# A change to a kernel

A Trainium2 kernel in raw Bass. Each change is traced through the code before it is run; then its result is given, and at the end why.

## The inputs

From the reference program:

~~~python
kernel_name = 'mk_cond_seq_d2_seqx_r4_5a461b'
~~~

The reference program's inputs, by name, type and shape:

~~~text
x: float32 [2, 1024, 256]
itok_B_0_7: int32 [2]
condB_safetyscore: float32 [2]
L0_cond_Wi: float32 [8, 256, 1024]
L0_cond_bi: float32 [8, 1024]
L0_cond_Wo: float32 [8, 1024, 256]
L0_cond_bo: float32 [8, 256]
L0_cond_gamma: float32 [8, 256]
L0_cond_beta: float32 [8, 256]
L1_cond_U: float32 [256, 32]
L1_cond_V: float32 [256, 32]
L1_cond_safety_bias: float32 [256]
L1_cond_gate_w1: float32 [64, 256]
L1_cond_gate_b1: float32 [64]
L1_cond_gate_w2: float32 [1, 64]
L1_cond_gate_b2: float32 [1]
L1_cond_resp_w: float32 [256, 32]
L1_cond_resp_b: float32 [256]
~~~

## The kernel

This version passes the check below. Parts that the changes do not touch are left out, as marked.

~~~python
from contextlib import ExitStack
import concourse.bass as bass
from concourse import mybir
P = 128
F32 = mybir.dt.float32
F32R = mybir.dt.float32r
I32 = mybir.dt.int32
ALU = mybir.AluOpType
ACT = mybir.ActivationFunctionType
AX_X = mybir.AxisListType.X
B, S, H = 2, 1024, 256
E, F = 8, 1024
R = 32
GH = 64
BT = 512
NB = B * S // BT
BPS = NB // B
TB = BT // P
TPS = S // P
NT = B * TPS
KH = H // P
NI = F // P
WC = 4
UPB = 3
HFS = 5
GROUPS = tuple((b * TB, TB) for b in range(NB - 1)) + ((NT - 4, 2), (NT - 2, 2))
PROJ_ORDER = (0, 1, 3, 2, 4)
RESP_ORDER = (0, 2, 4, 6, NT - 4, NT - 8, NT - 6, NT - 2)
LN_EPS = 1e-12
GS_EPS = 1e-8
def cond_seq_kernel(nc, x, itok, score, Wi, bi, Wo, bo, gamma, beta, U, V, safety_bias,
                    gate_w1, gate_b1, gate_w2, gate_b2, resp_w, resp_b, out):
    x_v = x.rearrange("b (n p) h -> p (b n) h", p=P)
    out_v = out.rearrange("b (n p) h -> p (b n) h", p=P)
    Wi_rows = Wi.rearrange("e h i -> (e h) i")
    Wo_rows = Wo.rearrange("e i h -> (e i) h")
    bi_rows = bi.rearrange("e (a p) -> (e a) p", p=P)
    with ExitStack() as ctx:
        def sb(name, shape, dt=F32):
            return ctx.enter_context(nc.sbuf_tensor(name, shape, dt))
        def bank(name):
            return ctx.enter_context(nc.psum_tensor(name, [P, 512], F32))
        def sem(name):
            return ctx.enter_context(nc.semaphore(name))
        xr = sb("xr", [P, NT, H])
        xT_hi = sb("xT_hi", [P, 2, KH, BT], F32R)
        xT_lo = sb("xT_lo", [P, 2, KH, BT], F32R)
        wi_raw = sb("wi_raw", [P, KH, F])
        wo_raw = sb("wo_raw", [P, NI, H])
        wi_hi = sb("wi_hi", [P, B, KH, F], F32R)
        wi_lo = sb("wi_lo", [P, B, KH, F], F32R)
        wo_hi = sb("wo_hi", [P, B, NI, H], F32R)
        wo_lo = sb("wo_lo", [P, B, NI, H], F32R)
        hf = sb("hf", [P, HFS, BT])
        h_hi = sb("h_hi", [P, NI, BT], F32R)
        h_lo = sb("h_lo", [P, NI, BT], F32R)
        hsT = sb("hsT", [P, NB, KH, BT])
        hs_sum = sb("hs_sum", [P, len(GROUPS), KH])
        bo2 = sb("bo2", [2, B, H])
        bo_hi2 = sb("bo_hi2", [2, B, H], F32R)
        bo_mov = sb("bo_mov", [P, B, H], F32R)
        bo_sta = sb("bo_sta", [P, P], F32R)
        bo_sgn = sb("bo_sgn", [2, 1])
        gb = sb("gb", [P, B, 2, H])
        bi_sb = sb("bi_sb", [B * NI, P])
        biT = sb("biT", [P, B * NI])
        bn6 = sb("bn6", [P, NT, 6])
        mv = sb("mv", [P, NT, 2])
        ve = sb("ve", [P, NT])
        rstd = sb("rstd", [P, NT])
        idx = sb("idx", [1, B], I32)
        ident = sb("ident", [P, P])
# ... lines 73 to 76 left out
        UV = sb("UV", [P, 2, KH, R])
        rw = sb("rw", [P, KH, R])
        UT = sb("UT", [R, H])
# ... lines 80 to 82 left out
        gram = sb("gram", [2 * R, R])
        gs = sb("gs", [2 * R, 2 * R])
# ... lines 85 to 106 left out
        row_t = sb("row_t", [P, 2])
        proj = sb("proj", [P, NT * P], F32R)
        w1_sb = sb("w1_sb", [GH, H])
        w1T = sb("w1T", [P, KH, GH])
        b1c = sb("b1c", [GH, 1])
        w2c = sb("w2c", [GH, 1])
        w2rep = sb("w2rep", [GH, P])
        b2c = sb("b2c", [P, 1])
        b2h = sb("b2h", [P, 1])
        sc_sb = sb("sc_sb", [P, B])
        mod_t = sb("mod_t", [P, B])
        mod_s = sb("mod_s", [P, B])
        h1 = sb("h1", [GH, B])
        act_t = sb("act_t", [P, B])
        act_s = sb("act_s", [P, B])
        strength = sb("strength", [P, B])
        up = [bank(f"up{i}") for i in range(UPB)]
        dn = [bank(f"dn{i}") for i in range(2)]
        tp = [bank(f"tp{i}") for i in range(2)]
        misc = bank("misc")
        idx_in = sem("idx_in")
        x_in = [sem(f"x_in{i}") for i in range(NB)]
        wi_in = [sem(f"wi_in{i}") for i in range(WC + 1)]
        wo_in = [sem(f"wo_in{i}") for i in range(B)]
        bi_in = sem("bi_in")
        bo_in = sem("bo_in")
        rows_in = [sem(f"rows_in{i}") for i in range(B)]
        uv_in = sem("uv_in")
        rw_in = sem("rw_in")
        gate_in = sem("gate_in")
        bias_in = sem("bias_in")
        out_done = sem("out_done")
        consts = sem("consts")
        gram_pe = sem("gram_pe")
        setup_pe = sem("setup_pe")
        setup_act = sem("setup_act")
        weights_done = sem("weights_done")
        rows_act = sem("rows_act")
# ... lines 145 to 147 left out
        tx_hi = sem("tx_hi")
        tx_lo = sem("tx_lo")
        th_done = sem("th_done")
        th_out = sem("th_out")
        wi0_hi = sem("wi0_hi")
        wi0_lo = sem("wi0_lo")
        wo0_hi = sem("wo0_hi")
        wo0_lo = sem("wo0_lo")
        w1_hi = sem("w1_hi")
        wi1_lo = sem("wi1_lo")
        wo1_lo = sem("wo1_lo")
        up_done = sem("up_done")
        gelu_done = sem("gelu_done")
        hlo_done = sem("hlo_done")
        down_done = sem("down_done")
        r_done = sem("r_done")
        bo_done = sem("bo_done")
        bn_done = sem("bn_done")
        mv_done = sem("mv_done")
        stat_done = sem("stat_done")
        rstd_done = sem("rstd_done")
        y_done = sem("y_done")
        hs_done = sem("hs_done")
        key_done = sem("key_done")
        row_done = sem("row_done")
        f_done = sem("f_done")
# ... lines 174 to 182 left out
        z_done = sem("z_done")
        g_act = sem("g_act")
        str_done = sem("str_done")
        sum_pe = sem("sum_pe")
        sum_dve = sem("sum_dve")
        fin_pe = sem("fin_pe")
        fin_dve = sem("fin_dve")
        fin_act = sem("fin_act")
        fin_pool = sem("fin_pool")
        dve_seq = sem("dve_seq")
        pool_seq = sem("pool_seq")
        block = ctx.enter_context(nc.Block())
        WCUT = F // WC
        KCUT = NI // WC
        resp_banks = [up[2], misc, up[2], misc, up[2], dn[0], dn[1], tp[1]]
        POOL_PAIR = len(RESP_ORDER) - 2
        sum_banks = [tp[1], dn[1]]
        WARM = 9
        GS_UNITS = ((0, 2, 4, 7), (1, 3, 5, 7), (1, 3, 5, 7), (0, 2, 4, 6))
        gs_places = [(0, "start", 0)]
        for blk in range(NB):
            gs_places += [(blk, "up", it) for it in GS_UNITS[blk]]
            gs_places += [(blk, "turn", 0)] + [(blk, "down", t) for t in range(TB)]
        gs_at = {place: i for i, place in enumerate(gs_places) if i < R}
        def wi_cut(t, b, c):
            return t[:, b, :, c * WCUT:(c + 1) * WCUT]
        def wo_cut(t, b, c):
            return t[:, b, c * KCUT:(c + 1) * KCUT, :]
        @block.sync
        def _(sp):
            sp.dma_start(idx[:], itok.rearrange("(a n) -> a n", a=1)).then_inc(idx_in, 16)
            sp.dma_start(xr[:, 0:TB, :], x_v[:, 0:TB, :]).then_inc(x_in[0], 16)
            sp.dma_start(UV[:, 0, :, :], U.rearrange("(k p) r -> p k r", p=P)).then_inc(uv_in, 16)
            sp.wait_ge(idx_in, 16)
            e = [sp.value_load(idx[0:1, 0:1], min_val=0, max_val=E - 1)]
            def wi_of(b):
                return Wi_rows[bass.ds(e[b] * H, H), :].rearrange("(k p) i -> p k i", p=P)
            def wo_of(b):
                return Wo_rows[bass.ds(e[b] * F, F), :].rearrange("(k p) h -> p k h", p=P)
            def rows_of(b):
                for j, src in enumerate((gamma, beta)):
                    sp.dma_start(gb[:, b, j, :],
                                 src[bass.ds(e[b], 1), :].to_broadcast([P, H])).then_inc(rows_in[b], 16)
            for c in range(WC):
                cut = slice(c * WCUT, (c + 1) * WCUT)
                sp.dma_start(wi_raw[:, :, cut], wi_of(0)[:, :, cut]).then_inc(wi_in[c], 16)
                if c == 0:
                    e += [sp.value_load(idx[0:1, b:b + 1], min_val=0, max_val=E - 1) for b in range(1, B)]
# ... lines 231 to 236 left out
            rows_of(0)
            sp.dma_start(xr[:, TB:2 * TB, :], x_v[:, TB:2 * TB, :]).then_inc(x_in[1], 16)
            sp.dma_start(w1_sb[:], gate_w1).then_inc(gate_in, 16)
            sp.dma_start(b1c[:], gate_b1.rearrange("(n a) -> n a", a=1)).then_inc(gate_in, 16)
# ... lines 241 to 258 left out
            for j, d in enumerate(RESP_ORDER):
                if j == POOL_PAIR:
                    sp.wait_ge(fin_pool, 1)
                else:
                    sp.wait_ge(fin_dve, j + 1 - (j > POOL_PAIR))
                sp.dma_start(out_v[:, d:d + 2, :], xr[:, d:d + 2, :]).then_inc(out_done, 16)
            n = 16 * len(RESP_ORDER)
            sp.wait_ge(out_done, n)
        @block.gpsimd
        def _(pool):
            g = nc.gpsimd
            count = {}
            def finish(ins, done=pool_seq):
                count[done.name] = count.get(done.name, 0) + 1
                ins.then_inc(done, 1)
                pool.wait_ge(done, count[done.name])
# ... lines 275 to 287 left out
            def gs_factor(i):
                pool.wait_ge(row_done, i + 1)
                d = gs_row[:, i % 2, i:i + 1]
                last = i == R - 1
                finish(g.tensor_tensor(gs_n[:, i:i + 1], d, half_pos[0:2 * R, :], ALU.pow))
                finish(g.tensor_scalar(gs_ne[:, i:i + 1], gs_n[:, i:i + 1], GS_EPS, None, ALU.add),
                       norms_in if last else pool_seq)
                if not last:
                    finish(g.tensor_tensor(gs_f[:, i:i + 1], gs_ne[:, i:i + 1], neg_two[0:2 * R, :],
                                           ALU.pow), f_done)
            def inv_std(d):
                pool.wait_ge(stat_done, d + 1)
                finish(g.tensor_tensor(rstd[:, d:d + 1], ve[:, d:d + 1], half_neg[:], ALU.pow), rstd_done)
            def gs_next(blk, phase, n):
                i = gs_at.get((blk, phase, n), R)
                if i + 1 < R:
                    gs_factor(i + 1)
# ... lines 305 to 317 left out
            pool.wait_ge(fin_act, 1)
            finish(g.tensor_tensor(xr[:, d:d + 2, :], scaled[:], xr[:, d:d + 2, :], ALU.add), fin_pool)
        @block.scalar
        def _(act):
            act.wait_ge(consts, 1)
            nc.scalar.activation(act_t[:, 0:1], ident[:, 0:1], ACT.Gelu)
            act.dma_start(UV[:, 1, :, :], V.rearrange("(k p) r -> p k r", p=P)).then_inc(uv_in, 16)
            def tx_evac(blk, k):
                act.wait_ge(tx_done, KH * blk + k + 1)
                nc.scalar.activation(xT_hi[:, blk % 2, k, :], tp[k][:], ACT.Copy).then_inc(tx_hi, 1)
            def th_evac(g):
                d, n = GROUPS[g]
                blk, t = divmod(d, TB)
                o = hsT[:, blk, :, t * P:(t + n) * P]
                if g == len(GROUPS) - 1:
                    act.wait_ge(th_done, KH * g + 1)
                    nc.scalar.activation(o, tp[0][:, 0:KH * n * P].rearrange("p (k t) -> p k t", k=KH),
                                         ACT.Copy).then_inc(th_out, 1)
                    return
                for k in range(KH):
                    act.wait_ge(th_done, KH * g + k + 1)
                    nc.scalar.activation(o[:, k, :], tp[k][:, 0:n * P], ACT.Copy,
                                         accum_out=hs_sum[:, g, k:k + 1]).then_inc(th_out, 1)
            def gelu(u):
                blk, it = divmod(u, NI)
                b = blk // BPS
                act.wait_ge(up_done, u + 1)
                if u >= HFS:
                    act.wait_ge(hlo_done, u - HFS + 1)
                bias = biT[:, b * NI + it:b * NI + it + 1]
                nc.scalar.activation(hf[:, u % HFS, :], up[u % UPB][:], ACT.Gelu, bias=bias)
                nc.scalar.activation(h_hi[:, it, :], up[u % UPB][:], ACT.Gelu, bias=bias)\
                  .then_inc(gelu_done, 1)
            def w1_part(n):
                m, c = divmod(n, WC)
                if m == 0:
                    act.wait_ge(wi_in[WC], 16)
                    o, raw = wi_cut(wi_hi, 1, c), wi_raw[:, :, c * WCUT:(c + 1) * WCUT]
                else:
                    act.wait_ge(wo_in[1], 16)
                    o, raw = wo_cut(wo_hi, 1, c), wo_raw[:, c * KCUT:(c + 1) * KCUT, :]
                nc.scalar.activation(o, raw, ACT.Copy).then_inc(w1_hi, 1)
            def proj_hi(j):
                d, n = GROUPS[PROJ_ORDER[j]]
                act.wait_ge(pj_done, j + 1)
                nc.scalar.activation(proj[0:96, d * P:(d + n) * P], up[j % 2][0:96, 0:n * P],
                                     ACT.Copy).then_inc(pj_hi, 1)
            def gate_relu(b):
                act.wait_ge(z_done, 2 * b + 1)
                nc.scalar.activation(h1[:, b:b + 1], misc[0:GH, 4:5], ACT.Relu, bias=b1c[:],
                                     scale=1.0 / S).then_inc(g_act, 1)
            def gate_tanh(b):
                act.wait_ge(z_done, 2 * b + 2)
                nc.scalar.activation(act_t[:, b:b + 1], misc[:, 8:9], ACT.Tanh, bias=b2h[:],
                                     scale=0.5).then_inc(g_act, 1)
            def w0_part(c):
                act.wait_ge(wi_in[c], 16)
                nc.scalar.activation(wi_cut(wi_hi, 0, c), wi_raw[:, :, c * WCUT:(c + 1) * WCUT],
                                     ACT.Copy).then_inc(wi0_hi, 1)
# ... lines 377 to 379 left out
            w0_part(1)
            act.wait_ge(setup_pe, 1)
            nc.scalar.activation(biT[:], misc[:, 0:B * NI], ACT.Copy).then_inc(setup_act, 1)
            w0_part(2)
            act.wait_ge(setup_act, 1)
            for blk in range(NB):
                for it in range(NI):
# ... lines 387 to 395 left out
                if blk == 0:
                    act.wait_ge(gate_in, 80)
                    nc.scalar.activation(mod_t[:], sc_sb[:], ACT.Tanh, scale=0.5).then_inc(gate_act, 1)
                    act.wait_ge(setup_pe, 2)
                    nc.scalar.activation(w1T[:].rearrange("p k n -> p (k n)"), misc[:, 0:KH * GH],
                                         ACT.Copy).then_inc(setup_act, 1)
                    act.wait_ge(setup_pe, 3)
                    nc.scalar.activation(UT[:], misc[0:R, 0:H], ACT.Copy)
                    nc.scalar.activation(rwT[:], misc[0:R, H:2 * H], ACT.Copy).then_inc(setup_act, 1)
                if blk == 1:
                    act.wait_ge(weights_done, 1)
                    for i in range(NB):
                        last = nc.scalar.activation(proj[96:P, i * BT:(i + 1) * BT],
# ... lines 409 to 414 left out
                if blk == 2:
                    act.wait_ge(gate_dve, 1)
                    gate_relu(0)
                    gate_tanh(0)
# ... lines 419 to 424 left out
            gate_tanh(1)
            act.wait_ge(fin_pe, POOL_PAIR + 1)
            act.wait_ge(str_done, 2)
            nc.scalar.activation(scaled[:].rearrange("p t h -> p (t h)"), resp_banks[POOL_PAIR][:],
                                 ACT.Copy, scale=strength[:, 1:2]).then_inc(fin_act, 1)
            proj_hi(4)
        @block.vector
        def _(dve):
            v = nc.vector
            seq = [0]
            def link(ins):
                seq[0] += 1
                ins.then_inc(dve_seq, 1)
                dve.wait_ge(dve_seq, seq[0])
            def tx_rest(blk, k):
                dve.wait_ge(tx_hi, KH * blk + k + 1)
                v.tensor_tensor(xT_lo[:, blk % 2, k, :], tp[k][:],
                                xT_hi[:, blk % 2, k, :].bitcast(F32), ALU.subtract).then_inc(tx_lo, 1)
            def wi_rest(b, c, done):
                v.tensor_tensor(wi_cut(wi_lo, b, c), wi_raw[:, :, c * WCUT:(c + 1) * WCUT],
                                wi_cut(wi_hi, b, c).bitcast(F32), ALU.subtract).then_inc(done, 1)
            def wo_rest(b, c, done):
                v.tensor_tensor(wo_cut(wo_lo, b, c), wo_raw[:, c * KCUT:(c + 1) * KCUT, :],
                                wo_cut(wo_hi, b, c).bitcast(F32), ALU.subtract).then_inc(done, 1)
            def w1_rest(n):
                m, c = divmod(n, WC)
                dve.wait_ge(w1_hi, n + 1)
                (wi_rest, wo_rest)[m](1, c, (wi1_lo, wo1_lo)[m])
            def gs_spread(i):
                if i < R:
                    if i > 0:
                        dve.wait_ge(gsu_done, i)
                    v.stream_shuffle(gs_row[:, i % 2, i:], gs[:, i:], [i] * R).then_inc(row_done, 1)
            def gs_outer(i):
                if i + 1 < R:
                    dve.wait_ge(row_done, i + 1)
                    v.tensor_scalar(gs_t[:], gs_row[:, i % 2, i + 1:R + i + 1], gs[:, i:i + 1],
                                    mask[:, i:i + 1], ALU.mult, ALU.mult).then_inc(key_done, 1)
            def gs_eliminate(i):
                if i + 1 < R:
                    cols = slice(i + 1, R + i + 1)
                    dve.wait_ge(f_done, i + 1)
                    dve.wait_ge(key_done, i + 1)
                    v.scalar_tensor_tensor(out=gs[:, cols], in0=gs_t[:],
                                           scalar=gs_f[:, i:i + 1], in1=gs[:, cols],
                                           op0=ALU.mult, op1=ALU.subtract, reverse1=True)\
                     .then_inc(gsu_done, 1)
            def gs_step(i):
                gs_eliminate(i)
                gs_spread(i + 1)
                gs_outer(i + 1)
            def bo_split():
                dve.wait_ge(bo_in, 16 * B)
                dve.wait_ge(consts, 4)
                v.tensor_copy(bo_sta[0:2, :], bo_sgn[:].to_broadcast([2, P]))
                link(v.tensor_copy(bo_hi2[:], bo2[:]))
                v.scalar_tensor_tensor(out=bo_mov[0:2, :, :], in0=bo2[:], scalar=ident[0:2, 1:2],
                                       in1=bo_hi2[:].bitcast(F32), op0=ALU.mult, op1=ALU.subtract,
                                       reverse1=True).then_inc(bo_done, 1)
            def h_low(u):
                dve.wait_ge(gelu_done, u + 1)
                v.tensor_tensor(h_lo[:, u % NI, :], hf[:, u % HFS, :],
                                h_hi[:, u % NI, :].bitcast(F32), ALU.subtract).then_inc(hlo_done, 1)
            def ln_sum(d):
                dve.wait_ge(down_done, d + 1)
                v.tensor_tensor(xr[:, d, :], dn[d % 2][:, 0:H], xr[:, d, :], ALU.add).then_inc(r_done, 1)
            def ln_partial(d):
                dve.wait_ge(r_done, d + 1)
                v.bn_stats(bn6[:, d, :], xr[:, d, :]).then_inc(bn_done, 1)
            def ln_moments(d):
                dve.wait_ge(bn_done, d + 1)
                v.bn_aggr(mv[:, d, :], bn6[:, d, :]).then_inc(mv_done, 1)
            def ln_guard(d):
                dve.wait_ge(mv_done, d + 1)
                v.tensor_scalar(ve[:, d:d + 1], mv[:, d, 1:2], LN_EPS, None, ALU.add).then_inc(stat_done, 1)
            def ln_gamma(d):
                if d % TPS == 0:
                    dve.wait_ge(rows_in[d // TPS], 32)
                dve.wait_ge(mv_done, d + 1)
                v.scalar_tensor_tensor(out=xr[:, d, :], in0=xr[:, d, :], scalar=mv[:, d, 0:1],
                                       in1=gb[:, d // TPS, 0, :], op0=ALU.subtract, op1=ALU.mult)\
                 .then_inc(y_done, 1)
            def ln_beta(d):
                dve.wait_ge(y_done, d + 1)
                dve.wait_ge(rstd_done, d + 1)
                v.scalar_tensor_tensor(out=xr[:, d, :], in0=xr[:, d, :], scalar=rstd[:, d:d + 1],
                                       in1=gb[:, d // TPS, 1, :], op0=ALU.mult, op1=ALU.add)\
                 .then_inc(hs_done, 1)
            def proj_rest(j):
                d, n = GROUPS[PROJ_ORDER[j]]
                o = proj[64:96, d * P:(d + n) * P]
                dve.wait_ge(pj_hi, j + 1)
                v.tensor_tensor(o, up[j % 2][64:96, 0:n * P], o.bitcast(F32), ALU.subtract)\
                 .then_inc(pj_lo, 1)
            def gate_strength(b):
                dve.wait_ge(g_act, 2 * b + 2)
                link(v.tensor_scalar(act_s[:, b:b + 1], act_t[:, b:b + 1], 0.5, 0.5, ALU.mult, ALU.add))
                v.tensor_tensor(strength[:, b:b + 1], act_s[:, b:b + 1], mod_s[:, b:b + 1], ALU.mult)\
                 .then_inc(str_done, 1)
                dve.wait_ge(str_done, b + 1)
            def final(j):
                d = RESP_ORDER[j]
                dve.wait_ge(fin_pe, j + 1)
                tiles = xr[:, d:d + 2, :].rearrange("p t h -> p (t h)")
                v.scalar_tensor_tensor(out=tiles, in0=resp_banks[j][:],
                                       scalar=strength[:, d // TPS:d // TPS + 1], in1=tiles,
                                       op0=ALU.mult, op1=ALU.add).then_inc(fin_dve, 1)
            dve.wait_ge(consts, 2)
            for q in range(2):
                rows = slice(q * R, (q + 1) * R)
                v.tensor_copy(mask[rows, :], below[rows, rows])
                v.tensor_copy(eye2[rows, :], ident[rows, rows])
                v.tensor_copy(gs[rows, R:2 * R], ident[rows, rows])
            link(v.tensor_tensor(row_t[96:P, 0:1], ident[96:P, 96:97], ident[96:P, 97:98], ALU.add))
            link(v.tensor_tensor(row_m[96:P, :], ident[96:P, 98:99], ident[96:P, 99:100], ALU.add))
            v.tensor_tensor(row_w[96:P, :], row_t[96:P, 0:1], row_m[96:P, :], ALU.subtract)\
             .then_inc(weights_done, 1)
            v.tensor_scalar(bo_sgn[:], ident[0:2, 1:2], -2.0, 1.0, ALU.mult, ALU.add)
            dve.wait_ge(gram_pe, 1)
            v.tensor_copy(gram[:], dn[0][0:2 * R, 0:R])
            link(v.tensor_copy(gs[:, 0:R], dn[0][0:2 * R, 0:R]))
            gs_spread(0)
            gs_outer(0)
            tx_rest(0, 0)
            dve.wait_ge(wi0_hi, 1)
            wi_rest(0, 0, wi0_lo)
            tx_rest(0, 1)
            gs_step(0)
            for c in (1, 2):
                dve.wait_ge(wi0_hi, c + 1)
                wi_rest(0, c, wi0_lo)
            for blk in range(NB):
                for it in range(NI):
                    u = blk * NI + it
                    if blk == 0 and 2 <= it < 2 + WC:
                        if it == 2:
                            dve.wait_ge(wo_in[0], 16)
# ... lines 562 to 564 left out
                    h_low(u)
                    if blk == 0 and it == 1:
                        bo_split()
                    if blk == 0 and it + 3 < WC:
                        dve.wait_ge(wi0_hi, it + 4)
                        wi_rest(0, it + 3, wi0_lo)
                    if blk == 0 and it >= NI - 2:
                        for c in (2 * (it - NI + 2), 2 * (it - NI + 2) + 1):
                            dve.wait_ge(wo0_hi, c + 1)
# ... lines 574 to 598 left out
                for t in range(TB):
                    d = blk * TB + t
                    step = gs_at.get((blk, "down", t), R)
                    if blk == 3 and t == 0:
                        dve.wait_ge(alg_pe, 1)
                        v.tensor_copy(gw_sb[R:2 * R, :], up[2][R:2 * R, 0:R])
                        v.tensor_copy(uo_top[:], misc[0:R, 0:R]).then_inc(alg_dve, 1)
                        uo = misc[:, 0:KH * R].rearrange("p (k r) -> p k r", k=KH)
                        for k in range(KH):
# ... lines 608 to 610 left out
                    if blk == 3 and t == 1:
                        dve.wait_ge(alg_pe, 2)
                        v.tensor_copy(vtv[:], up[2][0:R, 0:R].unsqueeze(1).to_broadcast([R, 3, R]))
                        v.tensor_copy(ur[:], misc[0:R, 0:H]).then_inc(alg_dve, 1)
                        dve.wait_ge(alg_pe, 3)
                        link(v.tensor_copy(g_hi[0:96, :], misc[0:96, 0:H]))
# ... lines 617 to 639 left out
                    if blk == 2 and t == 2:
                        dve.wait_ge(bias_in, 64)
                        link(v.tensor_copy(g_hi[96:P, :], bias_raw[96:P, :]))
                        v.scalar_tensor_tensor(out=resp_rhs[96:P, :], in0=bias_raw[96:P, :],
                                               scalar=row_m[96:P, :], in1=g_hi[96:P, :].bitcast(F32),
                                               op0=ALU.mult, op1=ALU.subtract, reverse1=True)
                if blk == 0:
                    dve.wait_ge(gate_act, 1)
                    v.tensor_scalar(b2h[:], b2c[:], 0.5, None, ALU.mult)
                    v.tensor_copy(w2rep[:], w2c[:].to_broadcast([GH, P]))
                    v.tensor_scalar(mod_s[:], mod_t[:], 0.5, 0.5, ALU.mult, ALU.add).then_inc(gate_dve, 1)
                if blk == 2:
                    gate_strength(0)
            dve.wait_ge(sum_pe, 1)
            for k in range(KH):
                v.tensor_copy(hs_sum[:, len(GROUPS) - 1, k:k + 1], sum_banks[k][:, 0:1]).then_inc(sum_dve, 1)
            proj_rest(3)
            gate_strength(1)
            final(4)
            final(5)
            proj_rest(4)
            final(7)
        @block.tensor
        def _(pe):
            def keep_warm(n):
                for _ in range(n):
                    nc.tensor.matmul(up[0][:, 0:P], ident[:], ident[:], start=True, stop=True)
            def x_transposes(blk, k):
                pe.wait_ge(x_in[blk], 16)
                if blk in (1, 2):
                    pe.wait_ge(tx_lo, KH * (blk - 1) + k + 1)
                elif blk >= 3:
                    pe.wait_ge(th_out, KH * (blk - 3) + k + 1)
                for t in range(TB):
                    last = nc.tensor.transpose(tp[k][:, t * P:(t + 1) * P],
                                               xr[:, blk * TB + t, k * P:(k + 1) * P], ident[:])
                last.then_inc(tx_done, 1)
            def hs_transposes(g):
                d, n = GROUPS[g]
                pe.wait_ge(hs_done, d + n)
                for k in range(KH):
                    if g + 2 < NB:
                        pe.wait_ge(tx_lo, KH * (g + 2) + k + 1)
                    else:
                        pe.wait_ge(th_out, KH * (g - 1) + k + 1)
                    for t in range(n):
                        last = nc.tensor.transpose(tp[k][:, t * P:(t + 1) * P],
                                                   xr[:, d + t, k * P:(k + 1) * P], ident[:])
                    last.then_inc(th_done, 1)
            def last_transposes(t):
                d, n = GROUPS[-1]
                pe.wait_ge(hs_done, d + t + 1)
                pe.wait_ge(th_out, KH * (len(GROUPS) - 1))
                for k in range(KH):
                    last = nc.tensor.transpose(tp[0][:, (k * n + t) * P:(k * n + t + 1) * P],
                                               xr[:, d + t, k * P:(k + 1) * P], ident[:])
                if t == n - 1:
                    last.then_inc(th_done, 1)
            def up_unit(u):
                blk, it = divmod(u, NI)
                b, s = blk // BPS, blk % 2
                if u >= UPB:
                    pe.wait_ge(gelu_done, u - UPB + 1)
                cut = slice(it * P, (it + 1) * P)
                hh, hl, lh = (wi_hi, xT_hi), (wi_hi, xT_lo), (wi_lo, xT_hi)
                order = [(0, hh), (0, hl), (1, hh), (0, lh), (1, lh), (1, hl)]
                for n, (k, (w, xs)) in enumerate(order):
                    if it == 0:
                        pe.wait_ge(tx_lo if xs is xT_lo else tx_hi, KH * blk + k + 1)
                    if blk == 0 and k == 0 and xs is xT_hi:
                        pe.wait_ge(wi0_lo if w is wi_lo else wi0_hi, it * WC // NI + 1)
                    if blk == BPS and it == 0 and n == 0:
                        pe.wait_ge(wi1_lo, WC - 1)
                    if blk == BPS and it == NI - NI // WC and n == 0:
                        pe.wait_ge(wi1_lo, WC)
                    last = nc.tensor.matmul(up[u % UPB][:], w[:, b, k, cut], xs[:, s, k, :],
                                            start=(n == 0), stop=(n == len(order) - 1))
                last.then_inc(up_done, 1)
            def down_tile(d):
                blk, t = divmod(d, TB)
                b = blk // BPS
                if d >= 2:
                    pe.wait_ge(r_done, d - 1)
                cut = slice(t * P, (t + 1) * P)
                new_wo = t == 0 and blk in (0, BPS)
                parts = [(h_hi, wo_hi), (h_lo, wo_hi), (h_hi, wo_lo)] if t == 0 and blk == 0 else \
                        [(h_hi, wo_hi), (h_hi, wo_lo), (h_lo, wo_hi)]
                if t == 0:
                    order = [(k, part) for part in parts[:2] for k in range(NI - 1)] \
                        + [(NI - 1, part) for part in parts[:2]] + [(k, parts[2]) for k in range(NI)]
                else:
                    order = [(k, part) for k in range(NI) for part in parts]
                if d == 0:
                    pe.wait_ge(bo_done, 1)
                nc.tensor.matmul(dn[d % 2][:, 0:H], bo_sta[:], bo_mov[:, b, :], start=True, stop=False)
                for n, (k, (h, w)) in enumerate(order):
                    if t == 0:
                        pe.wait_ge(hlo_done if h is h_lo else gelu_done, blk * NI + k + 1)
                    if new_wo:
                        c = k // KCUT
                        if w is wo_hi and blk == 0:
                            pe.wait_ge(wo0_hi, c + 1)
                        elif w is wo_hi:
                            pe.wait_ge(w1_hi, WC + c + 1)
                        elif w is wo_lo and blk == BPS:
                            pe.wait_ge(wo1_lo, c + 1)
                        elif w is wo_lo:
                            pe.wait_ge(wo0_lo, c + 1)
                    last = nc.tensor.matmul(dn[d % 2][:, 0:H], h[:, k, cut], w[:, b, k, :],
                                            start=False, stop=(n == len(order) - 1))
                    if blk >= 1 and (t, n) == (1, 12):
                        hs_transposes(blk - 1)
                    if blk == 3:
                        beside(t, n)
                last.then_inc(down_done, 1)
            def beside(t, n):
                if (t, n) == (1, 3):
                    pe.wait_ge(alg_dve, 1)
                    pe.wait_ge(setup_act, 3)
                    pe.wait_ge(gelu_done, NB * NI)
                    nc.tensor.matmul(up[2][R:2 * R, 0:R], gram[R:2 * R, :], LnT[R:2 * R, :],
                                     start=True, stop=True)
                    for j in range(KH):
                        small = nc.tensor.matmul(misc[:, j * R:(j + 1) * R], UT[:, j * P:(j + 1) * P],
                                                 LnT[0:R, :], start=True, stop=True)
                    small.then_inc(alg_pe, 1)
                if (t, n) == (1, 9):
                    pe.wait_ge(alg_dve, 3)
                    nc.tensor.matmul(up[2][0:R, 0:R], LnT[R:2 * R, :], gw_sb[R:2 * R, :],
                                     start=True, stop=True)
                    nc.tensor.matmul(misc[0:R, 0:H], uo_top[:], rwT[:], start=True, stop=True)\
                      .then_inc(alg_pe, 1)
                if (t, n) == (1, 15):
                    pe.wait_ge(alg_dve, 4)
                    nc.tensor.matmul(misc[0:96, 0:H], vtv[:].rearrange("p j r -> p (j r)"), ur[:],
                                     start=True, stop=True).then_inc(alg_pe, 1)
                if (t, n) == (1, 10):
                    project(0)
# ... lines 778 to 784 left out
                    response(2)
                    response(3)
                if (t, n) == (3, 16):
                    project(2)
            def project(j):
                g = PROJ_ORDER[j]
                d, n = GROUPS[g]
                blk, t = divmod(d, TB)
                if j == 0:
                    pe.wait_ge(alg_dve, 3)
                if j >= 2:
                    pe.wait_ge(pj_lo, j - 1)
                pe.wait_ge(gelu_done, NB * NI)
                pe.wait_ge(th_out, KH * (g + 1) if g < len(GROUPS) - 1 else KH * g + 1)
                for k in range(KH):
                    last = nc.tensor.matmul(up[j % 2][0:96, 0:n * P],
                                            urep[:, k, :, :].rearrange("p j r -> p (j r)"),
                                            hsT[:, blk, k, t * P:(t + n) * P],
                                            start=(k == 0), stop=(k == KH - 1))
                last.then_inc(pj_done, 1)
            def last_sums(t):
                d, n = GROUPS[-1]
                pe.wait_ge(hs_done, d + t + 1)
                if t == 0:
                    pe.wait_ge(th_out, KH * (len(GROUPS) - 1))
                    pe.wait_ge(r_done, NT)
                for k in range(KH):
                    last = nc.tensor.matmul(sum_banks[k][:, 0:1], xr[:, d + t, k * P:(k + 1) * P],
                                            ones[:], start=(t == 0), stop=(t == n - 1))
                if t == n - 1:
                    last.then_inc(sum_pe, 1)
            def gate_hidden(b, last_group):
                groups = (range(BPS), range(BPS, len(GROUPS)))[b]
                if b == 0:
                    pe.wait_ge(th_out, KH * BPS)
                elif last_group:
                    pe.wait_ge(sum_dve, KH)
                else:
                    pe.wait_ge(th_out, KH * (len(GROUPS) - 1))
                    pe.wait_ge(fin_dve, 4)
                for g in groups[-1:] if last_group else groups[:-1]:
                    for k in range(KH):
                        last = nc.tensor.matmul(misc[0:GH, 4:5], w1T[:, k, :], hs_sum[:, g, k:k + 1],
                                                start=(g == groups[0] and k == 0),
                                                stop=(g == groups[-1] and k == KH - 1))
                if last_group:
                    last.then_inc(z_done, 1)
            def gate_out(b):
                pe.wait_ge(g_act, 2 * b + 1)
                nc.tensor.matmul(misc[:, 8:9], w2rep[:], h1[:, b:b + 1], start=True, stop=True)\
                  .then_inc(z_done, 1)
            def response(j):
                d = RESP_ORDER[j]
                group = [g for g, (first, n) in enumerate(GROUPS) if first <= d < first + n][0]
                pe.wait_ge(pj_lo, PROJ_ORDER.index(group) + 1)
                if j == 0:
                    pe.wait_ge(rhs_dve, 1)
                    pe.wait_ge(rows_act, 1)
                if 2 <= j < 5:
                    pe.wait_ge(fin_dve, j - 1)
                elif j == 5:
                    pe.wait_ge(r_done, NT - 1)
                elif j > 5:
                    pe.wait_ge(sum_dve, KH)
                for t in range(2):
                    last = nc.tensor.matmul(resp_banks[j][:, t * H:(t + 1) * H],
                                            proj[:, (d + t) * P:(d + t + 1) * P],
                                            resp_rhs[:], start=True, stop=True)
                last.then_inc(fin_pe, 1)
            pe.wait_ge(consts, 1)
            keep_warm(WARM)
            x_transposes(0, 0)
            pe.wait_ge(uv_in, 32)
            for m in range(2):
                for k in range(KH):
                    last = nc.tensor.matmul(dn[0][m * R:(m + 1) * R, 0:R], UV[:, m, k, :], UV[:, m, k, :],
                                            start=(k == 0), stop=(k == KH - 1))
            last.then_inc(gram_pe, 1)
            x_transposes(0, 1)
            pe.wait_ge(bi_in, 32)
            nc.tensor.transpose(misc[:, 0:B * NI], bi_sb[:], ident[0:B * NI, 0:B * NI])\
              .then_inc(setup_pe, 1)
            for blk in range(NB):
                for it in range(NI):
                    up_unit(blk * NI + it)
                if blk + 1 < NB:
                    for k in range(KH):
                        x_transposes(blk + 1, k)
                for t in range(TB):
                    if blk == 0 and t == 1:
                        pe.wait_ge(gate_in, 80)
                        pe.wait_ge(setup_act, 1)
                        for k in range(KH):
                            last = nc.tensor.transpose(misc[:, k * GH:(k + 1) * GH],
                                                       w1_sb[:, k * P:(k + 1) * P], ident[0:GH, 0:GH])
                        last.then_inc(setup_pe, 1)
                    if blk == 0 and t == 2:
                        pe.wait_ge(rw_in, 16)
                        pe.wait_ge(setup_act, 2)
                        for k in range(KH):
                            nc.tensor.transpose(misc[0:R, k * P:(k + 1) * P], UV[:, 0, k, :], ident[:])
                        for k in range(KH):
                            last = nc.tensor.transpose(misc[0:R, H + k * P:H + (k + 1) * P],
# ... lines 888 to 911 left out
_INS = ["x", "itok_B_0_7", "condB_safetyscore", "L0_cond_Wi", "L0_cond_bi", "L0_cond_Wo", "L0_cond_bo",
# ... lines 913 to 915 left out
def kernel(**inputs):
# ... lines 917 to 922 left out
    for name in _INS:
        a = _np.ascontiguousarray(inputs[name])
        arrays[f"in_{name}"] = a
        args.append(nc.dram_tensor(f"in_{name}", a.shape, _mybir.dt.from_np(a.dtype), kind="ExternalInput").ap())
    out = nc.dram_tensor("out_0", (B, S, H), _mybir.dt.float32, kind="ExternalOutput").ap()
# ... lines 928 to 931 left out
~~~

## The check

Each version is built for the chip and then run in the instruction-level simulator with its race detector on. The run must end, and the outputs must be finite and agree with the reference within bounds. A version can fail by a data race, a semaphore race, a deadlock, NaN or inf, wrong values, a read of memory that it has not written, or a refusal by the build. The simulator fills memory that was never written with NaN and refuses most reads of bytes that still belong to an earlier tile.

## Change 1, to the kernel above

~~~diff
--- before.py
+++ after.py
@@ -21,8 +21,7 @@
 KH = H // P
 NI = F // P
 WC = 4
-UPB = 3
-HFS = 5
+UPB = 4
 GROUPS = tuple((b * TB, TB) for b in range(NB - 1)) + ((NT - 4, 2), (NT - 2, 2))
 PROJ_ORDER = (0, 1, 3, 2, 4)
 RESP_ORDER = (0, 2, 4, 6, NT - 4, NT - 8, NT - 6, NT - 2)
@@ -51,7 +50,6 @@
         wi_lo = sb("wi_lo", [P, B, KH, F], F32R)
         wo_hi = sb("wo_hi", [P, B, NI, H], F32R)
         wo_lo = sb("wo_lo", [P, B, NI, H], F32R)
-        hf = sb("hf", [P, HFS, BT])
         h_hi = sb("h_hi", [P, NI, BT], F32R)
         h_lo = sb("h_lo", [P, NI, BT], F32R)
         hsT = sb("hsT", [P, NB, KH, BT])
@@ -121,7 +119,8 @@
         act_s = sb("act_s", [P, B])
         strength = sb("strength", [P, B])
         up = [bank(f"up{i}") for i in range(UPB)]
-        dn = [bank(f"dn{i}") for i in range(2)]
+        dnb = bank("dnb")
+        dn = [dnb[:, i * H:(i + 1) * H] for i in range(2)]
         tp = [bank(f"tp{i}") for i in range(2)]
         misc = bank("misc")
         idx_in = sem("idx_in")
@@ -158,6 +157,7 @@
         wo1_lo = sem("wo1_lo")
         up_done = sem("up_done")
         gelu_done = sem("gelu_done")
+        hf_done = sem("hf_done")
         hlo_done = sem("hlo_done")
         down_done = sem("down_done")
         r_done = sem("r_done")
@@ -194,9 +194,9 @@
         block = ctx.enter_context(nc.Block())
         WCUT = F // WC
         KCUT = NI // WC
-        resp_banks = [up[2], misc, up[2], misc, up[2], dn[0], dn[1], tp[1]]
+        resp_banks = [up[2], misc, up[2], misc, up[2], dnb, up[3], tp[1]]
         POOL_PAIR = len(RESP_ORDER) - 2
-        sum_banks = [tp[1], dn[1]]
+        sum_banks = [tp[1], up[3]]
         WARM = 9
         GS_UNITS = ((0, 2, 4, 7), (1, 3, 5, 7), (1, 3, 5, 7), (0, 2, 4, 6))
         gs_places = [(0, "start", 0)]
@@ -342,12 +342,11 @@
                 blk, it = divmod(u, NI)
                 b = blk // BPS
                 act.wait_ge(up_done, u + 1)
-                if u >= HFS:
-                    act.wait_ge(hlo_done, u - HFS + 1)
                 bias = biT[:, b * NI + it:b * NI + it + 1]
-                nc.scalar.activation(hf[:, u % HFS, :], up[u % UPB][:], ACT.Gelu, bias=bias)
                 nc.scalar.activation(h_hi[:, it, :], up[u % UPB][:], ACT.Gelu, bias=bias)\
                   .then_inc(gelu_done, 1)
+                nc.scalar.activation(up[u % UPB][:], up[u % UPB][:], ACT.Gelu, bias=bias)\
+                  .then_inc(hf_done, 1)
             def w1_part(n):
                 m, c = divmod(n, WC)
                 if m == 0:
@@ -482,12 +481,12 @@
                                        in1=bo_hi2[:].bitcast(F32), op0=ALU.mult, op1=ALU.subtract,
                                        reverse1=True).then_inc(bo_done, 1)
             def h_low(u):
-                dve.wait_ge(gelu_done, u + 1)
-                v.tensor_tensor(h_lo[:, u % NI, :], hf[:, u % HFS, :],
+                dve.wait_ge(hf_done, u + 1)
+                v.tensor_tensor(h_lo[:, u % NI, :], up[u % UPB][:],
                                 h_hi[:, u % NI, :].bitcast(F32), ALU.subtract).then_inc(hlo_done, 1)
             def ln_sum(d):
                 dve.wait_ge(down_done, d + 1)
-                v.tensor_tensor(xr[:, d, :], dn[d % 2][:, 0:H], xr[:, d, :], ALU.add).then_inc(r_done, 1)
+                v.tensor_tensor(xr[:, d, :], dn[d % 2], xr[:, d, :], ALU.add).then_inc(r_done, 1)
             def ln_partial(d):
                 dve.wait_ge(r_done, d + 1)
                 v.bn_stats(bn6[:, d, :], xr[:, d, :]).then_inc(bn_done, 1)
@@ -541,8 +540,8 @@
              .then_inc(weights_done, 1)
             v.tensor_scalar(bo_sgn[:], ident[0:2, 1:2], -2.0, 1.0, ALU.mult, ALU.add)
             dve.wait_ge(gram_pe, 1)
-            v.tensor_copy(gram[:], dn[0][0:2 * R, 0:R])
-            link(v.tensor_copy(gs[:, 0:R], dn[0][0:2 * R, 0:R]))
+            v.tensor_copy(gram[:], dnb[0:2 * R, 0:R])
+            link(v.tensor_copy(gs[:, 0:R], dnb[0:2 * R, 0:R]))
             gs_spread(0)
             gs_outer(0)
             tx_rest(0, 0)
@@ -699,7 +698,7 @@
                 blk, it = divmod(u, NI)
                 b, s = blk // BPS, blk % 2
                 if u >= UPB:
-                    pe.wait_ge(gelu_done, u - UPB + 1)
+                    pe.wait_ge(hlo_done, u - UPB + 1)
                 cut = slice(it * P, (it + 1) * P)
                 hh, hl, lh = (wi_hi, xT_hi), (wi_hi, xT_lo), (wi_lo, xT_hi)
                 order = [(0, hh), (0, hl), (1, hh), (0, lh), (1, lh), (1, hl)]
@@ -731,7 +730,7 @@
                     order = [(k, part) for k in range(NI) for part in parts]
                 if d == 0:
                     pe.wait_ge(bo_done, 1)
-                nc.tensor.matmul(dn[d % 2][:, 0:H], bo_sta[:], bo_mov[:, b, :], start=True, stop=False)
+                nc.tensor.matmul(dn[d % 2], bo_sta[:], bo_mov[:, b, :], start=True, stop=False)
                 for n, (k, (h, w)) in enumerate(order):
                     if t == 0:
                         pe.wait_ge(hlo_done if h is h_lo else gelu_done, blk * NI + k + 1)
@@ -745,7 +744,7 @@
                             pe.wait_ge(wo1_lo, c + 1)
                         elif w is wo_lo:
                             pe.wait_ge(wo0_lo, c + 1)
-                    last = nc.tensor.matmul(dn[d % 2][:, 0:H], h[:, k, cut], w[:, b, k, :],
+                    last = nc.tensor.matmul(dn[d % 2], h[:, k, cut], w[:, b, k, :],
                                             start=False, stop=(n == len(order) - 1))
                     if blk >= 1 and (t, n) == (1, 12):
                         hs_transposes(blk - 1)
@@ -756,7 +755,7 @@
                 if (t, n) == (1, 3):
                     pe.wait_ge(alg_dve, 1)
                     pe.wait_ge(setup_act, 3)
-                    pe.wait_ge(gelu_done, NB * NI)
+                    pe.wait_ge(hlo_done, NB * NI)
                     nc.tensor.matmul(up[2][R:2 * R, 0:R], gram[R:2 * R, :], LnT[R:2 * R, :],
                                      start=True, stop=True)
                     for j in range(KH):
@@ -794,7 +793,7 @@
                     pe.wait_ge(alg_dve, 3)
                 if j >= 2:
                     pe.wait_ge(pj_lo, j - 1)
-                pe.wait_ge(gelu_done, NB * NI)
+                pe.wait_ge(hlo_done, NB * NI)
                 pe.wait_ge(th_out, KH * (g + 1) if g < len(GROUPS) - 1 else KH * g + 1)
                 for k in range(KH):
                     last = nc.tensor.matmul(up[j % 2][0:96, 0:n * P],
@@ -843,7 +842,7 @@
                 if 2 <= j < 5:
                     pe.wait_ge(fin_dve, j - 1)
                 elif j == 5:
-                    pe.wait_ge(r_done, NT - 1)
+                    pe.wait_ge(r_done, NT)
                 elif j > 5:
                     pe.wait_ge(sum_dve, KH)
                 for t in range(2):
@@ -857,7 +856,7 @@
             pe.wait_ge(uv_in, 32)
             for m in range(2):
                 for k in range(KH):
-                    last = nc.tensor.matmul(dn[0][m * R:(m + 1) * R, 0:R], UV[:, m, k, :], UV[:, m, k, :],
+                    last = nc.tensor.matmul(dnb[m * R:(m + 1) * R, 0:R], UV[:, m, k, :], UV[:, m, k, :],
                                             start=(k == 0), stop=(k == KH - 1))
             last.then_inc(gram_pe, 1)
             x_transposes(0, 1)
~~~

### Trace

1. The hunks, in order.
 - Constants: `UPB` goes from 3 to 4 and `HFS` disappears.
 - SBUF: `hf` is removed.
 - PSUM: `dn` was two banks. It is now one bank `dnb`, with `dn[i] = dnb[:, i * H:(i + 1) * H]`.
 - Semaphore `hf_done` is added.
 - `resp_banks[5]` becomes `dnb`, `resp_banks[6]` becomes `up[3]`, and `sum_banks[1]` becomes `up[3]`.
 - `gelu`: the `hlo_done` wait goes. `h_hi` is written first with `gelu_done`, then `up[u % UPB]` is overwritten in place with `hf_done`.
 - `h_low` waits for `hf_done` and reads `up[u % UPB]`.
 - `ln_sum`, both `down_tile` matmuls, the Gram matmuls and the two Gram copies take the new names.
 - `up_unit`, `beside` and `project` wait on `hlo_done` instead of `gelu_done`.
 - `response(5)` waits `r_done` for `NT` instead of `NT - 1`.

2. Space and shapes. Before: 3 `up` + 2 `dn` + 2 `tp` + 1 `misc` = 8 banks. After: 4 + 1 + 2 + 1 = 8. SBUF shrinks. With H = 256, `dn[0]` is columns 0–255 of `dnb` and `dn[1]` is columns 256–511, each 1 KiB, so both lie in one 2 KiB bank. Each matmul output stays inside that bank. The build has room.

3. Is the in-place Gelu legal? ACT reads and writes fp32 in PSUM, and the Trainium skill allows ScalarE 4-byte writes there. `h_low` takes one PSUM input and one SBUF input, which meets VectorE's limit of one PSUM tensor input. The in-place result is still Gelu of the same sum with the same `bias`, so `h_lo` keeps its meaning. Legal.

4. Does the second activation destroy what the first still needs? Both are on ACT, whose queue is strict FIFO. `h_hi` is issued first from `up[u % UPB]`, then the overwrite. `h_low` waits for the overwrite's `hf_done`, which comes after the `h_hi` activation in that FIFO. PE reads `h_hi` after `gelu_done`, now attached directly to its writer. Likely no fault follows from these lines, though whether queue order alone is enough for the unwaited overwrite is not settled here.

5. Ring of `up` banks. u = 0, 1, 2, 3 take banks 0, 1, 2, 3 without a wait. u = 4 returns to bank 0 and waits `hlo_done >= 1`, so `h_low(0)` has read bank 0, which itself followed both ACT accesses. u = 17 waits for 14, meaning `h_low(13)`, and 13 % 4 = 17 % 4 = 1. u = 31 waits for 28, meaning `h_low(27)`, both in bank 3. The ring is ordered, and by whole bank.

6. Can the tighter ring deadlock? `up_unit(4)` needs `h_low(0)`, which needs `gelu(0)`, which needs `up_unit(0)`. The printed DVE work before `h_low(0)` waits on `wi0_hi` up to 3, and ACT issues `w0_part(1)` and `w0_part(2)` before its unit loop. `bo_split` after `h_low(1)` waits for DMAs and constants. Before, `gelu(u)` needed `h_low(u - 5)`; now it needs `h_low(u - 4)` through PE. Parts of both unit loops are left out; the printed lines close no cycle.

7. Late users of the `up` banks. `beside` at (1, 3) waits `hlo_done >= 32`, so units 28 to 31 have left all four banks. `project` has the same wait. `last_sums` on `up[3]` comes after `r_done >= NT`, and on DVE those sums follow `h_low(31)`. `response(6)` on `up[3]` waits `sum_dve >= KH`, so both sum copies are finished. These close.

8. Users of `dnb` at the two ends. The Gram matmuls write `dnb[0:64, 0:32]`; DVE copies it after `gram_pe`. `down_tile(0)` waits `bo_done`, and `bo_split` is later on DVE, after the linked Gram copy. `response(5)` overwrites all 512 columns, and its wait for `r_done >= NT` covers both halves: `ln_sum(14)` read `dn[0]` and `ln_sum(15)` read `dn[1]`. Both ends close.

9. Do the two accumulation groups spoil each other's written bits? `down_tile(1)` opens with `start=True` on the right half. Per the Trainium skill's PSUM page, that clears bits, not data, over the whole bank. `down_tile(0)` has already issued its last matmul in PE order, and matmuls complete in program order, so no open sum loses its bits. The same holds for d = 2 against d = 1. The values in the other half survive. This suspicion closes as a matter of values.

10. What orders the DVE read of one half against PE writes to the other half? The lines are `pe.wait_ge(r_done, d - 1)` for d >= 2, and `dve.wait_ge(down_done, d + 1)` before `v.tensor_tensor(xr[:, d, :], dn[d % 2], xr[:, d, :], ALU.add)`.
 - d = 0: PE writes columns 0–255 and sets `down_done` to 1. DVE may start `ln_sum(0)`, reading columns 0–255.
 - d = 1: PE has no `r_done` wait at all. It starts with the bias matmul into columns 256–511, then 24 more matmuls.
 - d = 2: PE waits `r_done >= 1`, which is `ln_sum(0)` done. Nothing waits for `ln_sum(1)`, which reads columns 256–511 while PE writes 0–255.
 - d = 7: PE waits for 6, so `ln_sum(5)` is done; `ln_sum(6)` is free to overlap.
 - d = 15: PE waits for 14, so `ln_sum(13)` is done; `ln_sum(14)` is free to overlap.

11. Could another wait inside `down_tile` order them? At t = 0 it waits on `hlo_done` and `gelu_done`; for new weights it waits on weight parts. For t = 1 to 3 of block 0 the printed matmul loop has no wait tied to `ln_sum(d - 1)`. At blk 0, t = 1, PE waits `gate_in` and `setup_act`, neither set by DVE; t = 2 adds `rw_in` and `setup_act`. So `ln_sum(0)` and the matmuls of `down_tile(1)` are unordered in both directions, and the 25-matmul tile gives ample time for overlap.

12. Is disjoint columns enough? The Trainium skill's PSUM page says no: a TensorE write and a VectorE read in the same bank and quadrant at once collide even at disjoint columns, with a hardware error and wrong reader data. Both accesses span all 128 partitions, so all four quadrants are shared. Before the change, `dn[0]` and `dn[1]` were different banks and the same distance of two in `r_done` was enough. Now one bank needs a distance of one, and the wait is unchanged.

13. Weighing. The byte-level handoffs, the `up` ring, the new operand places and the response waits close. The open fault is PE writing `dnb` for tile d while DVE reads `dnb` for tile d - 1, first at d = 1 against `ln_sum(0)`, and recurring at later tiles. It should surface as a PSUM bank conflict in the race detector before any value is compared. The remaining doubt is whether the detector judges by bank or by bytes; by bytes alone nothing printed would fail.

Verdict before the run: it fails with a data race (chance of passing: 25 in 100).

### Result

The version failed with a data race.

~~~text
PsumBankConflict: PSUM bank conflict (core 0): DVE READ(dnb) and the earlier PE WRITE(dnb) both use PSUM bank 4, partitions 0-31, and nothing orders them: the earlier instruction is PE instruction #130 and engine DVE is only synchronized with PE instructions through #103.
Prior Instruction I-1527 :  PE Matmult out=[dt.float32@dnb_set+256:[[512, 128], [1, 256]]] in=[dt.float32r@wo_hi_set+1792:[[4096, 128], [1, 256]], dt.float32r@h_lo_set+3712:[[4096, 128], [1, 128]]] start_tensor_calc=False stop_tensor_calc=True tile_size=(128, 128) tile_position=(0, 0)  update:S[down_done]++1
Current Instruction I-787 : DVE TensorTensor wait:S[down_done]>=1 out=[dt.float32@xr_set:[[4096, 128], [1, 256]]] in=[dt.float32@dnb_set:[[512, 128], [1, 256]], dt.float32@xr_set:[[4096, 128], [1, 256]]] op=AluOpType.add  update:S[r_done]++1
~~~

## Trying a fix

Steps 10 to 12 found this. DVE I-787 is `ln_sum(0)`, waiting `down_done` >= 1; PE I-1527, #130, closes `down_tile(1)` at `dnb`+256. DVE knows PE only through #103. Each tile needs `ln_sum(d - 1)` finished, without closing a cycle through `alg_pe`.

~~~diff
--- before.py
+++ after.py
@@ -718,6 +718,6 @@
                 blk, t = divmod(d, TB)
                 b = blk // BPS
-                if d >= 2:
-                    pe.wait_ge(r_done, d - 1)
+                if d >= 1:
+                    pe.wait_ge(r_done, d)
                 cut = slice(t * P, (t + 1) * P)
                 new_wo = t == 0 and blk in (0, BPS)
@@ -752,6 +752,8 @@
                         beside(t, n)
                 last.then_inc(down_done, 1)
+                if blk == 3:
+                    beside(t, len(order))
             def beside(t, n):
-                if (t, n) == (1, 3):
+                if (t, n) == (0, 3 * NI):
                     pe.wait_ge(alg_dve, 1)
                     pe.wait_ge(setup_act, 3)
~~~

Waiting `r_done` >= d orders every `dnb` read before the next tile. DVE's `alg_pe` >= 1 wait at block 3, t = 0 likely precedes the left-out `ln_sum(12)`, so its matmuls move between tile 12's `down_done` and tile 13's wait; otherwise the two engines would deadlock. Left-out DVE lines may hide another wait on the next tile, and `response(5)` may sit inside one. Those unknowns weigh moderately against a pass. Chance of passing: 68 in 100.

The patched version passed the check.

The run bears out `pe.wait_ge(r_done, d)` as a cure: `dnb` passes from reader to writer by whole bank; not run on a chip. It gives up the overlap of `ln_sum(d - 1)` with `down_tile(d)`. The `beside` move rests on a guess at left-out DVE lines, and no run tested it alone. Another place is the banks: `UPB = 3` leaves room for two `dn` banks, at the cost of the fourth `up` bank.

## Why change 1 failed

The deciding rule is in the Trainium skill's PSUM page and in the message: engines conflict by bank and 32-partition quadrant, even at disjoint columns. Before the change, two separate `dn` banks protected these lines, so a handoff two tiles deep was enough. A chip would be harmed as well when the two accesses overlap: that page gives `PSUM_COLLISION` and wrong reader data.

The trace in hindsight. The trace's forecast was right. Steps 10 to 12 decided it, and they hold. Step 4 says of `gelu_done`, "now attached directly to its writer"; it was already attached to the `h_hi` activation before the change. The first result settles step 13's doubt: the detector reports by bank and partitions, since the columns were disjoint. Step 6 rested partly on left-out unit-loop lines; the patched version keeps that `up` ring and ran to the end, so the ring closes no cycle there.

To carry over. When two PSUM accumulators that alternate between engines are merged into column halves of one bank over the same quadrants, recheck the handoff distance: a wait two tiles back that sufficed for two banks leaves the neighbour tile's read unordered against the write, unless another wait orders them.
